# A change to a kernel

A Trainium2 kernel in raw Bass. Each change is traced through the code before it is run; then its result is given, and at the end why.

## The inputs

From the reference program:

~~~python
kernel_name = 'mk_early_fusion_d1_tok_img1024_r4_d3165b'
~~~

The reference program's inputs, by name, type and shape:

~~~text
x: float32 [8, 512, 256, 4]
txt: float32 [8, 128, 256]
L0_tok_weight: float32 [256, 4]
L0_tok_weighted_sum: float32 [256, 256]
L0_attn_W_Q: float32 [16, 64, 256]
L0_attn_b_Q: float32 [16, 64]
L0_attn_W_K: float32 [16, 64, 256]
L0_attn_b_K: float32 [16, 64]
L0_attn_W_V: float32 [16, 64, 256]
L0_attn_b_V: float32 [16, 64]
L0_attn_W_O: float32 [16, 256, 64]
L0_attn_b_O: float32 [256]
L0_ffn_w_gate: float32 [768, 256]
L0_ffn_w_up: float32 [768, 256]
L0_ffn_w_down: float32 [256, 768]
~~~

## The kernel

This version passes the check below. Parts that the changes do not touch are left out, as marked.

~~~python
import concourse.bass as bass
from concourse import mybir
from contextlib import ExitStack
F32, F16, I16, U16 = mybir.dt.float32, mybir.dt.float16, mybir.dt.int16, mybir.dt.uint16
I32, U32 = mybir.dt.int32, mybir.dt.uint32
ALU = mybir.AluOpType
ACT = mybir.ActivationFunctionType
AX = mybir.AxisListType
RMAX = bass.bass_isa.ReduceOp.max
B = 8
T_IMG, T_TXT = 512, 128
T = T_IMG + T_TXT
TT = T // 128
HT = T // 2
D = 256
KT = D // 128
DC = 4
HEADS, DH = 16, 64
HD = HEADS * DH
PAIRS = HEADS // 2
F = 768
FT = F // 128
BLK = 32
NBLK = FT * D // BLK
LN_EPS = 1e-5
QMAX16, QMAX4 = 32767.0, 7.0
W_SCALE = 8.0
M_UNIT = 32768.0
RING = 4
LEAD = 3
GC = 1024
NG = FT * B * T // GC
DT = 4
ND = B * TT // DT
class Ready:
    def __init__(self, eng, sem, base=0):
        self.eng, self.sem, self.base, self.n = eng, sem, base, 0
    def __call__(self, ins, wait=True):
        self.n += 1
        ins.then_inc(self.sem, 1)
        if wait:
            self.eng.wait_ge(self.sem, self.base + self.n)
def build(nc, xT, txt, ws, wb, wq, wk, wv, wo, bq, bk, bv, bo, w_up, w_gate, w_down, out):
    ctx = ExitStack()
    with ctx:
        sem = lambda name: ctx.enter_context(nc.semaphore(name))
# ... lines 47 to 49 left out
        def place(name, shape, dt, where=None):
            where = at if where is None else where
            n = mybir.dt.size(dt)
            for k in shape[1:]:
                n *= k
            t = nc.alloc_sbuf_tensor_at(name, shape, dt, offset=where[0])
            where[0] += -(-n // 32) * 32
            assert where[0] <= end, (name, where[0])
            return t
# ... lines 59 to 87 left out
        XB = 2 * KT * T
        x_at = at[0]
        X = place("X", [128, B * XB], F16)
# ... lines 91 to 111 left out
        v_all = place("v_all", [128, TT, HD], F32, a)
        qA = [place(f"qA{i}", [128, 2, T], F16, a) for i in range(2)]
        qB = [place(f"qB{i}", [128, 2, T], F16, a) for i in range(2)]
        kA = [place(f"kA{i}", [128, 2, T], F16, a) for i in range(2)]
        kB = [place(f"kB{i}", [128, 2, T], F16, a) for i in range(2)]
        v_pair = [place(f"v_pair{i}", [128, TT, 128], F32, a) for i in range(2)]
        probs = place("probs", [128, RING, 2, HT], F32, a)
        psum_p = place("psum_p", [128, 2, T], F32, a)
        o_raw = place("o_raw", [128, T], F32, a)
        inv = place("inv", [128, HT], F32, a)
# ... lines 122 to 127 left out
        G = place("G", [128, FT, B * T], F32, a)
# ... lines 129 to 149 left out
        ps = ctx.enter_context(nc.psum_tensor("ps", [128, 8, 512], F32))
        work = [ps[:, 0:2, :], ps[:, 2:4, :]]
        score = [ps[:, 4, 0:HT], ps[:, 5, 0:HT]]
        av = ps[:, 6:8, 0:HT]
        v_bank = [ps[:, 4:6, :], ps[:, 6:8, :]]
        h_dram = nc.dram_tensor("h_scratch", [B, TT, 128, D], F32, kind="Internal").ap()
        u_dram = nc.dram_tensor("u_scratch", [128, FT * B * T], F32, kind="Internal").ap()
        S_SCORE, S_OUT, S_X, S_XI, S_U, S_UM, S_G, S_GM, S_T, S_TM, S_O, S_OM, S_Y, S_TMP, S_RED, S_ALL = (
# ... lines 158 to 170 left out
        work_full = [sem("work0_full"), sem("work1_full")]
        work_free = [sem("work0_free"), sem("work1_free")]
        score_ready, prob_ready, av_done, av_saved = sem("score_ready"), sem("prob_ready"), sem("av_done"), sem("av_saved")
        sum_done, q_hi_ready, k_hi_ready = sem("sum_done"), sem("q_hi_ready"), sem("k_hi_ready")
        prep_chain, qk_ready, nmax_ready, row_chain = sem("prep_chain"), sem("qk_ready"), sem("nmax_ready"), sem("row_chain")
        unit_ready, v_staged = sem("unit_ready"), sem("v_staged")
        v_free, v_projected, v_copied = sem("v_free"), sem("v_projected"), sem("v_copied")
        o_hi_ready, o_lo_ready = sem("o_hi_ready"), sem("o_lo_ready")
        h_loaded, h2_stored, xn2_ready, x2_max = sem("h_loaded"), sem("h2_stored"), sem("xn2_ready"), sem("x2_max")
        red_ready, red_done, scales_ready, scale_chain = sem("red_ready"), sem("red_done"), sem("scales_ready"), sem("scale_chain")
        xh_ready, xl_ready, xq_chain = sem("xh_ready"), sem("xl_ready"), sem("xq_chain")
        unit_done, unit_copied, unit_max, u_stored = sem("unit_done"), sem("unit_copied"), sem("unit_max"), [sem(f"u_stored{i}") for i in range(4)]
        gq_ready, sg_ready, sq_ready, p_ready, p_max = sem("gq_ready"), sem("sg_ready"), sem("sq_ready"), sem("p_ready"), sem("p_max")
# ... lines 184 to 187 left out
        out_stored = [sem("out_stored0"), sem("out_stored1")]
        def n_prob(S, u, h):
            return 20 * (S + 1) + 2 * u + h + 1
        def n_av(S, u):
            return 10 * (S + 1) + u + 1
        def n_sum(S, u, h=1):
            half, j = divmod(u, TT)
            return 16 * (S + 1) + half * 8 + (max(j, 1) - 1) * 2 + h + 1
        def back(S, u, n):
            return (S, u - n) if u >= n else (S - 1, u - n + 10)
        START = [("Q", 0, 0), ("K", 0, 1)] + [("max", k, (1 + k) % 2) for k in range(10)] + [("row", 0, 1), ("Q", 1, 0), ("K", 1, 1)]
        TAIL = [("sum", 0, 0), ("inv", 0, 0), ("O", 0, 1), ("O", 1, 0), ("O", 2, 1), ("O", 3, 0), ("O", 4, 1),
                ("L", 0, 0), ("L", 1, 1), ("L", 2, 0), ("L", 3, 1), ("L", 4, 0)]
        def counted(order, x, upto=None):
            n = 0
            for name, k, y in order:
                n += x == y
                if (name, k) == upto:
                    break
            return n
        def slot_base(x, b, s, last=False):
            per_slot = 8 if x == 0 else 7
            per_batch = 8 * per_slot + counted(TAIL, x) - (2 if x == 0 else 0)
            skipped = (0 if s < 7 else (1 if s == 7 else (7 if x == 0 else 8))) if last else 0
            return counted(START, x) + per_batch * b + per_slot * s - skipped
        def n_work(b, s, use, i=0, last=False):
            first = isinstance(s, int) and s == 0
            no_max = isinstance(s, int) and (s == 8 or last and s == 7)
            if use == "sum":
                return 0, slot_base(0, b, s, last) - 1
            if use == "inv":
                return 0, slot_base(0, b, s, last) + (0 if no_max else 2)
            if use == "max":
                if i % 2:
                    return 0, slot_base(0, b, s, last) + (i + 1) // 2 - (1 if i < 4 and not first else 0)
                return 1, slot_base(1, b, s, last) + i // 2 + 1
            if use == "row":
                return 1, slot_base(1, b, s, last) + 6
            if use == "Q":
                return 0, slot_base(0, b, s, last) + 6
            return 1, slot_base(1, b, s, last) + 7
        def n_tail(b, last, use, i):
            x = {(name, k): y for name, k, y in TAIL}[use, i]
            return x, slot_base(x, b, 8, last) + counted(TAIL, x, (use, i)) - (2 if x == 0 else 0)
        def n_start(use, i=0):
            x = {(name, k): y for name, k, y in START}[use, i]
            return x, counted(START, x, (use, i))
        def slots(body, b, last):
            eng = body.eng
            body(b, 0, 0, False)
            with eng.Fori(0, 2) as g:
                body(b, 1 + 2 * g, 1, False)
                body(b, 2 + 2 * g, 0, False)
            body(b, 5, 1, last)
            body(b, 6, 0, last)
            body(b, 7, 1, last)
        block = ctx.enter_context(nc.Block())
        @block.sync
        def _(sp):
# ... lines 247 to 268 left out
            for k in range(4):
                sp.wait_ge(u_stored[k], 16 * (B * (2 if k < 2 else 1)))
            sp.wait_ge(xl_ready, B)
            for k in range(2):
# ... lines 273 to 286 left out
        def _(pool):
            pool.memset(ident[:, :], 0.0).then_inc(const_ready, 1)
            pool.memset(ident16[:, :], 0.0).then_inc(const_ready, 1)
            pool.wait_ge(const_ready, 2)
            for m in (ident, ident16):
                pool.affine_select(out=m[:, :], in_=m[:, :], compare_op=ALU.not_equal, fill=1.0, base=0,
                                   pattern=[[-1, 128]], channel_multiplier=1).then_inc(ident_ready, 1)
            pool.wait_ge(amax_ready, 1)
            pool.partition_all_reduce(amax_all[:, 0:7], amax[:, 0:7], 128, RMAX).then_inc(amax_reduced, 1)
            bo_b = bo_row[:, :].unsqueeze(1).to_broadcast([128, TT, D])
            pool.wait_ge(bias_loaded, 96)
            with pool.Fori(0, B) as b:
                pool.wait_ge(xn_ready, TT * (b + 1))
                hb = h_all[:, bass.ds(b * TT, TT), :]
                pool.tensor_tensor(hb, hb, bo_b, ALU.add).then_inc(bo_added, 1)
                pool.wait_ge(bo_added, b + 1)
                pool.dma_start(h_dram[bass.ds(b, 1)].rearrange("a j p d -> p (a j) d"), hb).then_inc(h_stored, 16)
            pool.wait_ge(h_stored, 16 * B)
            pool.wait_ge(work_full[0], 1)
            pool.sem_inc(sum_done, 16)
            def stage_v(S, pair, par):
                pool.wait_ge(av_done, 10 * S)
                pool.sem_inc(v_free, 1)
                nc.gpsimd.tensor_copy(v_pair[par][:, :, :], v_all[:, :, bass.ds(pair * 128, 128)]).then_inc(v_staged, 1)
            def pool_slot(b, s, par, last):
                S = 8 * b + s
                if isinstance(s, int) and s == 0:
                    pool.wait_ge(v_copied, TT * (b + 1))
                    stage_v(S, 0, 0)
                for half in range(2):
                    if half == 1 and not (isinstance(s, int) and s == 7):
                        stage_v(S + 1, s + 1, 1 - par)
                    for j in range(1, TT):
                        for h in range(2):
                            u = half * TT + j
                            dst = psum_p[:, h, half * HT:(half + 1) * HT]
                            pool.wait_ge(prob_ready, n_prob(S, u, h))
                            if j == 1:
                                if half == 0 and h == 0:
                                    sb = b - 1 if (isinstance(s, int) and s == 0) else b
                                    ss = 8 if (isinstance(s, int) and s == 0) else s
                                    x, n = n_work(sb, ss, "sum", last=last and ss != 8)
                                    pool.wait_ge(work_full[0], n)
                                src = probs[:, (10 * par + u - 1) % RING, h, :]
                            else:
                                pool.wait_ge(sum_done, n_sum(S, u - 1, h))
                                src = dst
                            pool.tensor_tensor(dst, src, probs[:, (10 * par + u) % RING, h, :], ALU.add).then_inc(sum_done, 1)
            pool_slot.eng = pool
            with pool.Fori(0, B - 1) as b:
                slots(pool_slot, b, False)
            slots(pool_slot, B - 1, True)
            for k in range(4):
                pool.wait_ge(red_ready, k + 1)
                width = 2 if k == 1 else 1
                pool.partition_all_reduce(sc[:, 18 + 2 * k:18 + 2 * k + width], sc[:, 26:26 + width], 128, RMAX).then_inc(red_done, 1)
        @block.tensor
        def _(pe):
            mm = nc.tensor.matmul
            def tok(b, i):
                pe.wait_ge(x_loaded[i], 16 * (b + 1))
                pe.wait_ge(h_copied, 4 * b + i + 1)
                for n in range(KT * DC):
                    k, d = divmod(n, DC)
                    last = mm(ps[:, i, 0:D], xbuf[i][:, k, d, :], w2[:, k, d, :], start=n == 0, stop=n == KT * DC - 1)
                last.then_inc(tok_done, 1)
            def xn_transposes(b):
                for i in range(TT):
                    pe.wait_ge(xn_ready, TT * b + i + 1)
                    pe.wait_ge(x_lo_ready, TT * b + (1 if i == 4 else 0))
                    for k in range(KT):
                        last = nc.tensor.transpose(ps[:, 4 + i % 4, k * 128:(k + 1) * 128], xn[:, i, k * 128:(k + 1) * 128], ident[:, :])
                    last.then_inc(xt_done, 1)
# ... lines 360 to 386 left out
            with pe.Fori(B - LEAD, B) as b:
                xn_transposes(b)
            def use(where, fill):
                x, n = where
                pe.wait_ge(work_free[x], n - 1)
                fill(work[x]).then_inc(work_full[x], 1)
            def project(wi, bb, pair):
                def fill(w):
                    n = 0
                    for k in range(KT):
                        for wt, xs in ((w_hi[wi], (0, 1)), (w_lo[wi], (0,))):
                            lhsT = wt[:, k, bass.ds(pair * 128, 128)]
                            for xp in xs:
                                for half in range(2):
                                    last = mm(w[:, half, 0:HT], lhsT, X[:, bass.ds(bb * XB + (xp * KT + k) * T + half * HT, HT)],
                                              start=n < 2, stop=n >= 10)
                                    n += 1
                    return last
                return fill
            def project_v(bb, j):
                if j > 1:
                    pe.wait_ge(v_copied, TT * bb + j - 1)
                n = 0
                for k in range(KT):
                    for xp, wt in ((0, w_hi[2]), (0, w_lo[2]), (1, w_hi[2])):
                        lhsT = X[:, bass.ds(bb * XB + (xp * KT + k) * T + j * 128, 128)]
                        for c in range(2):
                            last = mm(v_bank[j % 2][:, c, :], lhsT, wt[:, k, c * 512:(c + 1) * 512], start=n < 2, stop=n >= 10)
                            n += 1
                last.then_inc(v_projected, 1)
            def max_tile(par, i):
                def fill(w):
                    t, h = divmod(i, 2)
                    for half in range(2):
                        last = mm(w[:, half, 0:HT], qA[par][:, h, t * 128:(t + 1) * 128], kA[par][:, h, half * HT:(half + 1) * HT],
                                  start=True, stop=True)
                    return last
                return fill
            def max_row(w):
                flat = w.rearrange("p a n -> p (a n)")
                for h in range(2):
                    for t in range(TT):
                        last = mm(flat[64 + 32 * h:65 + 32 * h, t * 128:(t + 1) * 128], nmax16[:, 2 * t + h:2 * t + h + 1], ident16[:, :],
                                  start=True, stop=True)
                return last
            def sum_rows(w):
                for i in range(4):
                    h, half = divmod(i, 2)
                    last = mm(w[32 * i:32 * i + 32, 0, 0:HT], ones[:, :], psum_p[:, h, half * HT:(half + 1) * HT], start=True, stop=True)
                return last
            def spread_inv(w):
                for half in range(2):
                    for h in range(2):
                        row = 32 * (2 * h + half)
                        last = mm(w[64 * h:64 * h + 64, half, 0:HT], ident[:, row:row + 1].to_broadcast([128, DH]), inv[:, :], start=True, stop=True)
                return last
            def out_tile(j):
                def fill(w):
                    n = 0
                    for p in range(PAIRS):
                        for ot, wt in ((o_hi, wo_hi), (o_hi, wo_lo), (o_lo, wo_hi)):
                            last = mm(w[:, 0, 0:D], ot[:, p, j * 128:(j + 1) * 128], wt[:, p, :], start=n == 0, stop=n == 3 * PAIRS - 1)
                            n += 1
                    return last
                return fill
            def xn2_tile(j):
                def fill(w):
                    for k in range(KT):
                        last = nc.tensor.transpose(w[:, 0, k * 128:(k + 1) * 128], xn2[:, j, k * 128:(k + 1) * 128], ident[:, :])
                    return last
                return fill
            def pe_slot(b, s, par, last):
                S = 8 * b + s
                nxt = not (last and isinstance(s, int) and s == 7)
                ahead = nxt and not (last and isinstance(s, int) and s == 6)
                finish = not (isinstance(s, int) and s == 0)
                other = 1 - par
                if finish:
                    pe.wait_ge(work_free[1], n_work(b, s - 1, "row", last=last)[1])
                def attend(u):
                    half, j = divmod(u, TT)
                    if u == 0:
                        pe.wait_ge(v_staged, S + 1)
                        pe.wait_ge(av_saved, S)
                    pe.wait_ge(prob_ready, n_prob(S, u, 1))
                    for h in range(2):
                        last = mm(av[64 * h:64 * h + 64, half, :], v_pair[par][:, j, 64 * h:64 * h + 64],
                                  probs[:, (10 * par + u) % RING, h, :], start=j == 0, stop=j == TT - 1)
                    last.then_inc(av_done, 1)
                def maximum_of(i):
                    if nxt and 0 <= i < 10:
                        use(n_work(b, s, "max", i, last), max_tile(other, i))
                if not finish:
                    pe.wait_ge(v_copied, TT * (b + 1))
                for u in range(10):
                    half, j = divmod(u, TT)
                    for h in range(2):
                        pe.wait_ge(prob_ready, n_prob(*back(S, u, 1), h))
                        mm(score[h], kA[par][:, h, j * 128:(j + 1) * 128], qA[par][:, h, half * HT:(half + 1) * HT], start=True, stop=False)
                        mm(score[h], kB[par][0:65, h, j * 128:(j + 1) * 128], qB[par][0:65, h, half * HT:(half + 1) * HT],
                           start=False, stop=True).then_inc(score_ready, 1)
                    if u == 0 and finish:
                        pe.wait_ge(sum_done, 16 * (S + 1))
                        use(n_work(b, s, "sum", last=last), sum_rows)
                    if u == 3 and nxt:
                        pe.wait_ge(qk_ready, S + 2)
                    maximum_of(2 * (u - 3))
                    if u == 9 and nxt:
                        pe.wait_ge(nmax_ready, S + 2)
                        use(n_work(b, s, "row", last=last), max_row)
                    if u:
                        attend(u - 1)
                    maximum_of(2 * (u - 3) + 1)
                    if u == 4 and finish:
                        use(n_work(b, s, "inv", last=last), spread_inv)
                if ahead:
                    use(n_work(b, s, "Q", last=last), project(0, b + (s + 2) // 8, (s + 2) % 8))
                attend(9)
                if ahead:
                    use(n_work(b, s, "K", last=last), project(1, b + (s + 2) // 8, (s + 2) % 8))
            pe_slot.eng = pe
            def pe_tail(b, last):
                if not last:
                    project_v(b + 1, 0)
                pe.wait_ge(sum_done, 16 * (8 * b + 9))
                use(n_tail(b, last, "sum", 0), sum_rows)
                if not last:
                    pe.wait_ge(av_saved, 8 * (b + 1))
                    project_v(b + 1, 1)
                use(n_tail(b, last, "inv", 0), spread_inv)
                if not last:
                    project_v(b + 1, 2)
                pe.wait_ge(o_lo_ready, 8 * (b + 1))
                for i in range(TT):
                    use(n_tail(b, last, "O", i), out_tile(i))
                if not last:
                    project_v(b + 1, 3)
                    project_v(b + 1, 4)
                for i in range(TT):
                    pe.wait_ge(xn2_ready, TT * b + i + 1)
                    use(n_tail(b, last, "L", i), xn2_tile(i))
# ... lines 528 to 536 left out
            pe.wait_ge(qk_ready, 1)
            for i in range(10):
                use(n_start("max", i), max_tile(0, i))
            pe.wait_ge(nmax_ready, 1)
            use(n_start("row"), max_row)
            use(n_start("Q", 1), project(0, 0, 1))
            use(n_start("K", 1), project(1, 0, 1))
            with pe.Fori(0, B - 1) as b:
                slots(pe_slot, b, False)
                pe_tail(b, False)
            slots(pe_slot, B - 1, True)
            pe_tail(B - 1, True)
            pe.sem_inc(unit_done, 2 * FT)
            pe.sem_inc(y_done, DT)
            pe.wait_ge(work_free[0], n_tail(B - 1, True, "L", 4)[1])
            pe.wait_ge(work_free[1], n_tail(B - 1, True, "L", 3)[1])
            with pe.Fori(0, B // 2) as bb:
                for par in range(2):
# ... lines 555 to 587 left out
        def _(act):
# ... lines 589 to 601 left out
            def copy_h(b):
                for i in range(4):
                    act.wait_ge(tok_done, 4 * b + i + 1)
                    fn(h_all[:, bass.ds(b * TT + i, 1), :].rearrange("p a d -> p (a d)"), ps[:, i, 0:D], ACT.Copy).then_inc(h_copied, 1)
            def split_x(b):
                for i in range(TT):
                    act.wait_ge(xt_done, TT * b + i + 1)
                    dst = X[:, bass.ds(b * XB, KT * T)].rearrange("p (k t) -> p k t", k=KT)[:, :, i * 128:(i + 1) * 128]
                    fn(dst, ps[:, 4 + i % 4, 0:D].rearrange("p (k t) -> p k t", k=KT), ACT.Copy).then_inc(x_hi_ready, 1)
            act.sem_inc(h_copied, 4)
            with act.Fori(0, LEAD) as b:
                copy_h(b)
            act.wait_ge(wmul_ready, 1)
            for i in range(4):
                dst = w_hi[i][:, :, :].rearrange("p k n -> p (k n)") if i < 3 else wo_hi[:, :, :].rearrange("p k n -> p (k n)")
                fn(dst, w_raw[i][:, :], ACT.Copy, scale=wmul[:, i:i + 1]).then_inc(w_hi_ready, 1)
            for w in range(3):
                for g in range(2):
# ... lines 620 to 622 left out
                    for m in range(2):
# ... lines 624 to 626 left out
                        else:
                            dst = ffn_hi[w][:, :].rearrange("p (f n) -> p f n", n=D)[:, 3 * g:3 * g + 3, m * 128:(m + 1) * 128]
                            src = ps[:, bank + m, 0:384].rearrange("p (f n) -> p f n", n=128)
                        fn(dst, src, ACT.Copy, scale=wmul[:, 4 + w:5 + w]).then_inc(ffn_hi_ready, 1)
            act.wait_ge(w_lo_ready, 4)
            with act.Fori(0, B - LEAD) as b:
# ... lines 633 to 638 left out
            act.sem_inc(prob_ready, 20)
            def hi_part(dst, wi, sem_hi, where, P, pair, par):
                x, n = where
                act.wait_ge(work_full[x], n)
                for h in range(2):
                    fn(dst[par][0:64, h, :].rearrange("p (a n) -> p a n", a=2), work[x][64 * h:64 * h + 64, :, 0:HT], ACT.Identity,
                       bias=b_scaled[64 * h:64 * h + 64, wi, bass.ds(pair, 1)]).then_inc(sem_hi, 1)
            def move_rows(where, par):
                x, n = where
                act.wait_ge(work_full[x], n)
                for h in range(2):
                    flat = work[x].rearrange("p a n -> p (a n)")
                    ins = fn(qB[par][64:65, h, :], flat[64 + 32 * h:65 + 32 * h, 0:T], ACT.Copy)
                    ins.then_inc(work_free[x] if h else row_chain, 1)
            def copy_v(bb, j):
                act.wait_ge(v_projected, TT * bb + j + 1)
                fn(v_all[:, j, :], v_bank[j % 2].rearrange("p a n -> p (a n)"), ACT.Copy).then_inc(v_copied, 1)
            def o_high(b, s, last):
                act.wait_ge(work_free[0], n_work(b, s, "inv", last=last)[1])
                act.wait_ge(work_full[1], slot_base(1, b, 0) - 2)
                fn(o_hi[:, bass.ds(s - 1, 1), :].rearrange("p a t -> p (a t)"), o_norm[:, :], ACT.Identity,
                   bias=b_scaled[:, 2, bass.ds(s - 1, 1)]).then_inc(o_hi_ready, 1)
            def act_slot(b, s, par, last):
                S = 8 * b + s
                nxt = not (last and isinstance(s, int) and s == 7)
                ahead = nxt and not (last and isinstance(s, int) and s == 6)
                finish = not (isinstance(s, int) and s == 0)
                other = 1 - par
                for u in range(10):
                    act.wait_ge(av_done, n_av(*back(S, u, RING)))
                    act.wait_ge(sum_done, n_sum(*back(S, u, RING)))
                    for h in range(2):
                        act.wait_ge(score_ready, 20 * S + 2 * u + h + 1)
                        fn(probs[:, (10 * par + u) % RING, h, :], score[h], ACT.Exp, scale=S_SCORE).then_inc(prob_ready, 1)
                    if u == 0 and nxt and finish:
                        hi_part(kA, 1, k_hi_ready, n_work(b, s - 1, "K"), S + 1, (s + 1) % 8, other)
                    if u == 5 and finish:
                        o_high(b, s, last)
                if nxt:
                    move_rows(n_work(b, s, "row", last=last), other)
                if ahead:
                    hi_part(qA, 0, q_hi_ready, n_work(b, s, "Q", last=last), S + 2, (s + 2) % 8, par)
                act.wait_ge(av_done, n_av(S, 9))
                fn(o_raw[:, :].rearrange("p (a n) -> p a n", a=2), av, ACT.Copy).then_inc(av_saved, 1)
            act_slot.eng = act
            def act_tail(b, last):
                if not last:
                    hi_part(kA, 1, k_hi_ready, n_work(b, 7, "K"), 8 * b + 9, 1, 1)
                    act.wait_ge(v_staged, 8 * (b + 1))
                    copy_v(b + 1, 0)
                    copy_v(b + 1, 1)
                o_high(b, 8, last)
                if not last:
                    for j in range(2, TT):
                        copy_v(b + 1, j)
                for i in range(TT):
                    x, n = n_tail(b, last, "L", i)
                    act.wait_ge(work_full[x], n)
                    dst = X32[:, bass.ds(b * (XB // 2), KT * T)].rearrange("p (k t) -> p k t", k=KT)[:, :, i * 128:(i + 1) * 128]
                    fn(dst, work[x][:, 0, 0:D].rearrange("p (k t) -> p k t", k=KT), ACT.Copy).then_inc(work_free[x], 1)
            hi_part(qA, 0, q_hi_ready, n_start("Q", 0), 0, 0, 0)
            hi_part(kA, 1, k_hi_ready, n_start("K", 0), 0, 0, 0)
            for j in range(TT):
                copy_v(0, j)
            move_rows(n_start("row"), 0)
            hi_part(qA, 0, q_hi_ready, n_start("Q", 1), 1, 1, 1)
            hi_part(kA, 1, k_hi_ready, n_start("K", 1), 1, 1, 1)
            with act.Fori(0, B - 1) as b:
                slots(act_slot, b, False)
                act_tail(b, False)
            slots(act_slot, B - 1, True)
            act_tail(B - 1, True)
            act.wait_ge(h2_stored, 16 * B)
            with act.Fori(0, B) as b:
                for n in range(2 * FT):
# ... lines 714 to 716 left out
                    if w == 0:
                        act.wait_ge(u_stored[f % 4], 16 * (b * (2 if f % 4 < 2 else 1) + f // 4))
                        act.wait_ge(unit_max, 12 * b + (n - 7 if n >= 8 else 0))
                        dst = ubuf[f % 4][:, :]
                    else:
                        dst = G[:, f, bass.ds(b * T, T)]
                    fn(dst.rearrange("p (a n) -> p a n", a=2), src, ACT.Copy).then_inc(unit_copied, 1)
            act.wait_ge(scales_ready, 2)
            fn(warm[:, :], ones[:, 0:1], ACT.Sigmoid)
            with act.Fori(0, NG // 2) as c:
                for k in range(2):
                    n = 2 * c + k
                    act.wait_ge(p_ready, n + 1)
                    fn(gq[k][:, :], Gf[:, bass.ds(n * GC, GC)], ACT.Copy, scale=S_GM).then_inc(gq_ready, 1)
                    act.wait_ge(gq_ready, n + 1)
                    fn(sg[k][:, :], gq[k][:, :], ACT.Sigmoid, scale=S_G).then_inc(sg_ready, 1)
            act.wait_ge(scales_ready, 3)
            with act.Fori(0, NG // 2) as c:
                for k in range(2):
                    n = 2 * c + k
                    act.wait_ge(t_ready, n + 1)
                    fn(tq[k][:, :], Gf[:, bass.ds(n * GC, GC)], ACT.Copy, scale=S_TM).then_inc(tq_ready, 1)
                    act.wait_ge(u_loaded[k], 16 * (c + 1))
                    fn(uq[k][:, :], uin[k][:, :], ACT.Copy, scale=S_UM).then_inc(uq_ready, 1)
            od = out.rearrange("b (j p) d -> (b j) p d", p=128)
            with act.Fori(0, ND // 2) as c:
# ... lines 743 to 748 left out
        def _(dve):
# ... lines 750 to 757 left out
            for i in range(3):
                step(v.tensor_reduce(amax[:, i:i + 1], w_raw[i][:, :], op=ALU.max, axis=AX.X, apply_absolute_value=True), wait=False)
            dve.wait_ge(wo_loaded, 16)
            step(v.tensor_reduce(amax[:, 3:4], w_raw[3][:, :], op=ALU.max, axis=AX.X, apply_absolute_value=True), wait=False)
            dve.wait_ge(bias_loaded, 96)
            step(v.tensor_reduce(bmax[:, :], b_raw[:, :, :], op=ALU.max, axis=AX.X, apply_absolute_value=True), wait=False)
            dve.wait_ge(ffn_w_loaded, 48)
            for i in range(3):
                step(v.tensor_reduce(blk_max[:, i, :], ffn_raw[i][:, :].rearrange("p (n c) -> p n c", c=BLK), op=ALU.max, axis=AX.X,
                                     apply_absolute_value=True), wait=i == 2)
            step(v.tensor_reduce(amax[:, 4:7], blk_max[:, :, :], op=ALU.max, axis=AX.X))
            v.scalar_tensor_tensor(amax[:, 0:3], bmax[:, :], 1.0 / 16, amax[:, 0:3], ALU.mult, ALU.max).then_inc(amax_ready, 1)
            dve.wait_ge(amax_reduced, 1)
            step(v.tensor_scalar(amax_all[:, 0:7], amax_all[:, 0:7], 1e-30, None, ALU.max))
# ... lines 772 to 808 left out
            NORM = 2 + 3 + 12
# ... lines 810 to 830 left out
            def normalise(dst, src, ready):
                for j in range(TT):
                    v.tensor_scalar(dst[:, j, :], src(j), bn2[:, j, 0:1], rs[:, 0, j:j + 1], ALU.subtract, ALU.mult).then_inc(ready, 1)
# ... lines 834 to 850 left out
            for par in range(2):
                v.memset(kB[par][64:65, :, :], M_UNIT).then_inc(unit_ready, 1)
            def low_part(Pq, where, wi, par, pair):
                x, n = where
                hi, sem_hi = ((qA, q_hi_ready), (kA, k_hi_ready))[wi]
                dst, rows = ((qA, slice(64, 128)), (kB, slice(0, 64)))[wi]
                for h in range(2):
                    bias = b_second if h else b_scaled
                    dve.wait_ge(sem_hi, 2 * Pq + h + 1)
                    ins = v.scalar_tensor_tensor(dst[par][rows, h, :].rearrange("p (a n) -> p a n", a=2), work[x][64 * h:64 * h + 64, :, 0:HT],
                                                 bias[0:64, wi, bass.ds(pair, 1)],
                                                 hi[par][0:64, h, :].rearrange("p (a n) -> p a n", a=2), ALU.add, ALU.subtract)
                    ins.then_inc(work_free[x] if h else prep_chain, 1)
                if wi == 0:
                    v.tensor_copy(qB[par][0:64, :, :], qA[par][0:64, :, :]).then_inc(prep_chain, 1)
                else:
                    v.tensor_copy(kA[par][64:128, :, :], kA[par][0:64, :, :]).then_inc(qk_ready, 1)
            def low_parts(Pq, where_q, where_k, par, pair):
                low_part(Pq, where_q, 0, par, pair)
                low_part(Pq, where_k, 1, par, pair)
            def maximum(where, i):
                x, n = where
                dve.wait_ge(work_full[x], n)
                v.tensor_reduce(nmax[:, i:i + 1], work[x][:, :, 0:HT], op=ALU.max, axis=AX.XY, negate=True).then_inc(work_free[x], 1)
            def to_unit(last_where):
                x, n = last_where
                dve.wait_ge(work_free[x], n)
                v.tensor_scalar(nmax16[:, :], nmax[:, :], 1.0 / M_UNIT, None, ALU.mult).then_inc(nmax_ready, 1)
            def invert_sums(b, s, last):
                x, n = n_work(b, s, "sum", last=last)
                dve.wait_ge(work_full[x], n)
                v.reciprocal(inv[:, :], work[x][:, 0, 0:HT]).then_inc(work_free[x], 1)
            def scale_output(b, s, last):
                x, n = n_work(b, s, "inv", last=last)
                dve.wait_ge(work_full[x], n)
                dve.wait_ge(av_saved, 8 * b + s)
                dve.wait_ge(o_lo_ready, 8 * b + s - 1)
                v.tensor_tensor(o_norm[:, :].rearrange("p (a n) -> p a n", a=2), o_raw[:, :].rearrange("p (a n) -> p a n", a=2),
                                work[x][:, :, 0:HT], ALU.mult).then_inc(work_free[x], 1)
            def o_low(b, s):
                dve.wait_ge(o_hi_ready, 8 * b + s)
                one = lambda t: t[:, bass.ds(s - 1, 1), :].rearrange("p a t -> p (a t)")
                v.scalar_tensor_tensor(one(o_lo), o_norm[:, :], b_scaled[:, 2, bass.ds(s - 1, 1)], one(o_hi), ALU.add, ALU.subtract).then_inc(o_lo_ready, 1)
            def dve_slot(b, s, par, last):
                S = 8 * b + s
                nxt = not (last and isinstance(s, int) and s == 7)
                zero = isinstance(s, int) and s == 0
                other = 1 - par
                if nxt and not zero:
                    low_part(S + 1, n_work(b, s - 1, "Q"), 0, other, (s + 1) % 8)
                if not zero:
                    invert_sums(b, s, last)
                if nxt and not zero:
                    low_part(S + 1, n_work(b, s - 1, "K"), 1, other, (s + 1) % 8)
                if not nxt:
                    scale_output(b, s, last)
                if nxt:
                    for i in range(10):
                        maximum(n_work(b, s, "max", i, last), i)
                        if i == 3 and not zero:
# ... lines 911 to 915 left out
                    o_low(b, s)
            dve_slot.eng = dve
            def dve_tail(b, last):
                if not last:
                    low_part(8 * b + 9, n_work(b, 7, "Q"), 0, 1, 1)
                invert_sums(b, 8, last)
                if not last:
                    low_part(8 * b + 9, n_work(b, 7, "K"), 1, 1, 1)
                scale_output(b, 8, last)
                o_low(b, 8)
                dve.wait_ge(h_loaded, 16 * (b + 1))
                for i in range(TT):
                    x, n = n_tail(b, last, "O", i)
                    dve.wait_ge(work_full[x], n)
                    v.scalar_tensor_tensor(h2[:, i, :], work[x][:, 0, 0:D], S_OUT, h2[:, i, :], ALU.mult, ALU.add).then_inc(work_free[x], 1)
                x, n = n_tail(b, last, "O", TT - 1)
                dve.wait_ge(work_free[x], n)
                row_stats(B + b, lambda j: h2[:, j, :])
                dve.wait_ge(work_full[0], slot_base(0, b, 0))
                normalise(xn2, lambda j: h2[:, j, :], xn2_ready)
                dve.wait_ge(xn2_ready, TT * (b + 1))
                v.tensor_reduce(xmax[:, bass.ds(b, 1)], xn2[:, :, :], op=ALU.max, axis=AX.XY, apply_absolute_value=True).then_inc(x2_max, 1)
            low_parts(0, n_start("Q", 0), n_start("K", 0), 0, 0)
            for i in range(10):
                maximum(n_start("max", i), i)
            to_unit(n_start("max", 9))
            low_parts(1, n_start("Q", 1), n_start("K", 1), 1, 1)
            with dve.Fori(0, B - 1) as b:
                slots(dve_slot, b, False)
                dve_tail(b, False)
            slots(dve_slot, B - 1, True)
            dve_tail(B - 1, True)
            scale_link = Ready(dve, scale_chain)
            def tensor_max(k, parts):
                for n, p in enumerate(parts):
                    ins = v.tensor_reduce(sc[:, 26 + n:27 + n], p, op=ALU.max, axis=AX.X)
                    if n < len(parts) - 1:
                        scale_link(ins, wait=False)
                ins.then_inc(red_ready, 1)
                dve.wait_ge(red_done, k + 1)
                return [sc[:, 18 + 2 * k + n:19 + 2 * k + n] for n in range(len(parts))]
            def quant_scale(top, unit, scale, mult):
                scale_link(v.tensor_scalar(S_TMP, top, unit, 1.0 / QMAX16, ALU.mult, ALU.mult))
                scale_link(v.tensor_scalar(scale, S_TMP, 1e-12, None, ALU.max))
                scale_link(v.reciprocal(S_ALL, scale))
                ins = v.tensor_scalar(mult, S_ALL, unit, None, ALU.mult)
                return ins
# ... lines 963 to 967 left out
            for x, k in ((0, 4), (1, 3)):
                dve.wait_ge(work_free[x], n_tail(B - 1, True, "L", k)[1])
            def quantise_x(b, par):
                dve.wait_ge(xl_ready, b)
                dve.wait_ge(unit_done, 2 * FT * b)
                v.tensor_scalar(xq[:, :], X32[:, bass.ds(b * (XB // 2), KT * T)], S_XI, None, ALU.mult).then_inc(xq_chain, 1)
                dve.wait_ge(xq_chain, b + 1)
                flat = lambda t: t[par][:, :, :].rearrange("p k t -> p (k t)")
                v.tensor_copy(flat(xh), xq[:, :]).then_inc(xh_ready, 1)
                dve.wait_ge(xh_ready, b + 1)
                v.tensor_tensor(flat(xl), xq[:, :], flat(xh), ALU.subtract).then_inc(xl_ready, 1)
            def unit_maxima(b, ns):
                for n in ns:
                    f, w = divmod(n, 2)
                    dve.wait_ge(unit_copied, 2 * FT * b + n + 1)
                    src, dst = (ubuf[f % 4][:, :], umax) if w == 0 else (G[:, f, bass.ds(b * T, T)], gmax)
                    v.tensor_reduce(dst[:, bass.ds(b * FT + f, 1)], src, op=ALU.max, axis=AX.X, apply_absolute_value=True).then_inc(unit_max, 1)
            quantise_x(0, 0)
            with dve.Fori(0, B // 2 - 1) as bb:
# ... lines 987 to 1003 left out
            with dve.Fori(0, NG // 2) as c:
                for k in range(2):
# ... lines 1006 to 1012 left out
                    dve.wait_ge(p_ready, n + 3)
                    v.tensor_reduce(pmax[:, bass.ds(n, 1)], g, op=ALU.max, axis=AX.X, apply_absolute_value=True).then_inc(p_max, 1)
            dve.wait_ge(p_max, NG)
            top, = tensor_max(2, [pmax[:, :]])
# ... lines 1017 to 1034 left out
            def quantise_o(n, k):
                dve.wait_ge(ol_ready, n)
                dve.wait_ge(y_done, DT * n)
                v.tensor_scalar(oq[:, :, :], G[:, :, bass.ds(n * DT * 128, DT * 128)], S_OM, None, ALU.mult).then_inc(oq_ready, 1)
                dve.wait_ge(oq_ready, n + 1)
                v.tensor_copy(oh[k][:, :, :], oq[:, :, :]).then_inc(oh_ready, 1)
                dve.wait_ge(oh_ready, n + 1)
                v.tensor_tensor(ol[k][:, :, :], oq[:, :, :], oh[k][:, :, :], ALU.subtract).then_inc(ol_ready, 1)
            def results(n, c, k):
                dve.wait_ge(hin_loaded[k], 16 * (c + 1))
                dve.wait_ge(out_stored[k], 16 * c)
                for j in range(DT):
                    dve.wait_ge(y_done, DT * (n + 1) + j + 1)
                    v.scalar_tensor_tensor(yout[k][:, j, :], ps[:, 4 * k + j, 0:D], S_Y, hin[k][:, j, :], ALU.mult, ALU.add).then_inc(y_ready, 1)
# ... lines 1049 to 1057 left out
def kernel(**inputs):
# ... lines 1059 to 1082 left out
    args = [nc.dram_tensor(k, v.shape, mybir.dt.from_np(v.dtype), kind="ExternalInput").ap() for k, v in arrays.items()]
    out = nc.dram_tensor("out", (B, T, D), F32, kind="ExternalOutput").ap()
# ... lines 1085 to 1088 left out
~~~

## The check

Each version is built for the chip and then run in the instruction-level simulator with its race detector on. The run must end, and the outputs must be finite and agree with the reference within bounds. A version can fail by a data race, a semaphore race, a deadlock, NaN or inf, wrong values, a read of memory that it has not written, or a refusal by the build. The simulator fills memory that was never written with NaN and refuses most reads of bytes that still belong to an earlier tile.

## Change 1, to the kernel above

~~~diff
--- before.py
+++ after.py
@@ -174,7 +174,7 @@
         sum_done, q_hi_ready, k_hi_ready = sem("sum_done"), sem("q_hi_ready"), sem("k_hi_ready")
         prep_chain, qk_ready, nmax_ready, row_chain = sem("prep_chain"), sem("qk_ready"), sem("nmax_ready"), sem("row_chain")
         unit_ready, v_staged = sem("unit_ready"), sem("v_staged")
-        v_free, v_projected, v_copied = sem("v_free"), sem("v_projected"), sem("v_copied")
+        v_projected, v_copied = sem("v_projected"), sem("v_copied")
         o_hi_ready, o_lo_ready = sem("o_hi_ready"), sem("o_lo_ready")
         h_loaded, h2_stored, xn2_ready, x2_max = sem("h_loaded"), sem("h2_stored"), sem("xn2_ready"), sem("x2_max")
         red_ready, red_done, scales_ready, scale_chain = sem("red_ready"), sem("red_done"), sem("scales_ready"), sem("scale_chain")
@@ -195,7 +195,7 @@
             return 16 * (S + 1) + half * 8 + (max(j, 1) - 1) * 2 + h + 1
         def back(S, u, n):
             return (S, u - n) if u >= n else (S - 1, u - n + 10)
-        START = [("Q", 0, 0), ("K", 0, 1)] + [("max", k, (1 + k) % 2) for k in range(10)] + [("row", 0, 1), ("Q", 1, 0), ("K", 1, 1)]
+        START = [("Q", 0, 0), ("K", 0, 1)] + [("max", k, (1 + k) % 2) for k in range(10)] + [("row", 0, 1), ("Q", 1, 0)]
         TAIL = [("sum", 0, 0), ("inv", 0, 0), ("O", 0, 1), ("O", 1, 0), ("O", 2, 1), ("O", 3, 0), ("O", 4, 1),
                 ("L", 0, 0), ("L", 1, 1), ("L", 2, 0), ("L", 3, 1), ("L", 4, 0)]
         def counted(order, x, upto=None):
@@ -208,7 +208,7 @@
         def slot_base(x, b, s, last=False):
             per_slot = 8 if x == 0 else 7
             per_batch = 8 * per_slot + counted(TAIL, x) - (2 if x == 0 else 0)
-            skipped = (0 if s < 7 else (1 if s == 7 else (7 if x == 0 else 8))) if last else 0
+            skipped = (0 if s < 7 else (1 - x if s == 7 else 7)) if last else 0
             return counted(START, x) + per_batch * b + per_slot * s - skipped
         def n_work(b, s, use, i=0, last=False):
             first = isinstance(s, int) and s == 0
@@ -220,12 +220,12 @@
             if use == "max":
                 if i % 2:
                     return 0, slot_base(0, b, s, last) + (i + 1) // 2 - (1 if i < 4 and not first else 0)
-                return 1, slot_base(1, b, s, last) + i // 2 + 1
+                return 1, slot_base(1, b, s, last) + i // 2 + 2
             if use == "row":
-                return 1, slot_base(1, b, s, last) + 6
+                return 1, slot_base(1, b, s, last) + 7
             if use == "Q":
                 return 0, slot_base(0, b, s, last) + 6
-            return 1, slot_base(1, b, s, last) + 7
+            return 1, slot_base(1, b, s, last) + 1
         def n_tail(b, last, use, i):
             x = {(name, k): y for name, k, y in TAIL}[use, i]
             return x, slot_base(x, b, 8, last) + counted(TAIL, x, (use, i)) - (2 if x == 0 else 0)
@@ -304,18 +304,9 @@
             pool.wait_ge(h_stored, 16 * B)
             pool.wait_ge(work_full[0], 1)
             pool.sem_inc(sum_done, 16)
-            def stage_v(S, pair, par):
-                pool.wait_ge(av_done, 10 * S)
-                pool.sem_inc(v_free, 1)
-                nc.gpsimd.tensor_copy(v_pair[par][:, :, :], v_all[:, :, bass.ds(pair * 128, 128)]).then_inc(v_staged, 1)
             def pool_slot(b, s, par, last):
                 S = 8 * b + s
-                if isinstance(s, int) and s == 0:
-                    pool.wait_ge(v_copied, TT * (b + 1))
-                    stage_v(S, 0, 0)
                 for half in range(2):
-                    if half == 1 and not (isinstance(s, int) and s == 7):
-                        stage_v(S + 1, s + 1, 1 - par)
                     for j in range(1, TT):
                         for h in range(2):
                             u = half * TT + j
@@ -455,28 +446,28 @@
                         last = nc.tensor.transpose(w[:, 0, k * 128:(k + 1) * 128], xn2[:, j, k * 128:(k + 1) * 128], ident[:, :])
                     return last
                 return fill
+            def attend(S, par, u):
+                half, j = divmod(u, TT)
+                if u == 0:
+                    pe.wait_ge(v_staged, S + 1)
+                    pe.wait_ge(av_saved, S)
+                pe.wait_ge(prob_ready, n_prob(S, u, 1))
+                for h in range(2):
+                    last = mm(av[64 * h:64 * h + 64, half, :], v_pair[par][:, j, 64 * h:64 * h + 64],
+                              probs[:, (10 * par + u) % RING, h, :], start=j == 0, stop=j == TT - 1)
+                last.then_inc(av_done, 1)
             def pe_slot(b, s, par, last):
                 S = 8 * b + s
                 nxt = not (last and isinstance(s, int) and s == 7)
                 ahead = nxt and not (last and isinstance(s, int) and s == 6)
                 finish = not (isinstance(s, int) and s == 0)
                 other = 1 - par
-                if finish:
-                    pe.wait_ge(work_free[1], n_work(b, s - 1, "row", last=last)[1])
-                def attend(u):
-                    half, j = divmod(u, TT)
-                    if u == 0:
-                        pe.wait_ge(v_staged, S + 1)
-                        pe.wait_ge(av_saved, S)
-                    pe.wait_ge(prob_ready, n_prob(S, u, 1))
-                    for h in range(2):
-                        last = mm(av[64 * h:64 * h + 64, half, :], v_pair[par][:, j, 64 * h:64 * h + 64],
-                                  probs[:, (10 * par + u) % RING, h, :], start=j == 0, stop=j == TT - 1)
-                    last.then_inc(av_done, 1)
                 def maximum_of(i):
                     if nxt and 0 <= i < 10:
                         use(n_work(b, s, "max", i, last), max_tile(other, i))
-                if not finish:
+                if finish:
+                    pe.wait_ge(work_free[1], n_work(b, s - 1, "row", last=last)[1])
+                else:
                     pe.wait_ge(v_copied, TT * (b + 1))
                 for u in range(10):
                     half, j = divmod(u, TT)
@@ -485,27 +476,30 @@
                         mm(score[h], kA[par][:, h, j * 128:(j + 1) * 128], qA[par][:, h, half * HT:(half + 1) * HT], start=True, stop=False)
                         mm(score[h], kB[par][0:65, h, j * 128:(j + 1) * 128], qB[par][0:65, h, half * HT:(half + 1) * HT],
                            start=False, stop=True).then_inc(score_ready, 1)
-                    if u == 0 and finish:
+                    if u == 0 and nxt:
+                        use(n_work(b, s, "K", last=last), project(1, b + (s + 1) // 8, (s + 1) % 8))
+                    if u == 1 and finish:
                         pe.wait_ge(sum_done, 16 * (S + 1))
                         use(n_work(b, s, "sum", last=last), sum_rows)
                     if u == 3 and nxt:
                         pe.wait_ge(qk_ready, S + 2)
                     maximum_of(2 * (u - 3))
-                    if u == 9 and nxt:
+                    if u == 5 and finish:
+                        use(n_work(b, s, "inv", last=last), spread_inv)
+                    if u >= 2:
+                        attend(S, par, u - 2)
+                    elif finish:
+                        attend(S - 1, other, 8 + u)
+                    maximum_of(2 * (u - 3) + 1)
+                    if u == 8 and nxt:
                         pe.wait_ge(nmax_ready, S + 2)
                         use(n_work(b, s, "row", last=last), max_row)
-                    if u:
-                        attend(u - 1)
-                    maximum_of(2 * (u - 3) + 1)
-                    if u == 4 and finish:
-                        use(n_work(b, s, "inv", last=last), spread_inv)
                 if ahead:
                     use(n_work(b, s, "Q", last=last), project(0, b + (s + 2) // 8, (s + 2) % 8))
-                attend(9)
-                if ahead:
-                    use(n_work(b, s, "K", last=last), project(1, b + (s + 2) // 8, (s + 2) % 8))
             pe_slot.eng = pe
             def pe_tail(b, last):
+                attend(8 * b + 7, 1, 8)
+                attend(8 * b + 7, 1, 9)
                 if not last:
                     project_v(b + 1, 0)
                 pe.wait_ge(sum_done, 16 * (8 * b + 9))
@@ -540,7 +534,6 @@
             pe.wait_ge(nmax_ready, 1)
             use(n_start("row"), max_row)
             use(n_start("Q", 1), project(0, 0, 1))
-            use(n_start("K", 1), project(1, 0, 1))
             with pe.Fori(0, B - 1) as b:
                 slots(pe_slot, b, False)
                 pe_tail(b, False)
@@ -658,6 +651,13 @@
                 act.wait_ge(work_full[1], slot_base(1, b, 0) - 2)
                 fn(o_hi[:, bass.ds(s - 1, 1), :].rearrange("p a t -> p (a t)"), o_norm[:, :], ACT.Identity,
                    bias=b_scaled[:, 2, bass.ds(s - 1, 1)]).then_inc(o_hi_ready, 1)
+            def save_output(S):
+                act.wait_ge(av_done, n_av(S, 9))
+                fn(o_raw[:, :].rearrange("p (a n) -> p a n", a=2), av, ACT.Copy).then_inc(av_saved, 1)
+            def stage_v(S, pair, par):
+                act.wait_ge(av_done, 10 * S)
+                act.wait_ge(v_copied, TT * (S // 8 + 1))
+                fn(v_pair[par][:, :, :], v_all[:, :, bass.ds(pair * 128, 128)], ACT.Copy).then_inc(v_staged, 1)
             def act_slot(b, s, par, last):
                 S = 8 * b + s
                 nxt = not (last and isinstance(s, int) and s == 7)
@@ -670,20 +670,22 @@
                     for h in range(2):
                         act.wait_ge(score_ready, 20 * S + 2 * u + h + 1)
                         fn(probs[:, (10 * par + u) % RING, h, :], score[h], ACT.Exp, scale=S_SCORE).then_inc(prob_ready, 1)
-                    if u == 0 and nxt and finish:
-                        hi_part(kA, 1, k_hi_ready, n_work(b, s - 1, "K"), S + 1, (s + 1) % 8, other)
-                    if u == 5 and finish:
+                    if u == 0 and nxt:
+                        hi_part(kA, 1, k_hi_ready, n_work(b, s, "K", last=last), S + 1, (s + 1) % 8, other)
+                    if u == 1 and finish:
+                        save_output(S - 1)
+                    if u == 4 and not (isinstance(s, int) and s == 7):
+                        stage_v(S + 1, s + 1, other)
+                    if u == 6 and finish:
                         o_high(b, s, last)
-                if nxt:
-                    move_rows(n_work(b, s, "row", last=last), other)
+                    if u == 8 and nxt:
+                        move_rows(n_work(b, s, "row", last=last), other)
                 if ahead:
                     hi_part(qA, 0, q_hi_ready, n_work(b, s, "Q", last=last), S + 2, (s + 2) % 8, par)
-                act.wait_ge(av_done, n_av(S, 9))
-                fn(o_raw[:, :].rearrange("p (a n) -> p a n", a=2), av, ACT.Copy).then_inc(av_saved, 1)
             act_slot.eng = act
             def act_tail(b, last):
+                save_output(8 * b + 7)
                 if not last:
-                    hi_part(kA, 1, k_hi_ready, n_work(b, 7, "K"), 8 * b + 9, 1, 1)
                     act.wait_ge(v_staged, 8 * (b + 1))
                     copy_v(b + 1, 0)
                     copy_v(b + 1, 1)
@@ -691,6 +693,7 @@
                 if not last:
                     for j in range(2, TT):
                         copy_v(b + 1, j)
+                    stage_v(8 * (b + 1), 0, 0)
                 for i in range(TT):
                     x, n = n_tail(b, last, "L", i)
                     act.wait_ge(work_full[x], n)
@@ -700,9 +703,9 @@
             hi_part(kA, 1, k_hi_ready, n_start("K", 0), 0, 0, 0)
             for j in range(TT):
                 copy_v(0, j)
+            stage_v(0, 0, 0)
             move_rows(n_start("row"), 0)
             hi_part(qA, 0, q_hi_ready, n_start("Q", 1), 1, 1, 1)
-            hi_part(kA, 1, k_hi_ready, n_start("K", 1), 1, 1, 1)
             with act.Fori(0, B - 1) as b:
                 slots(act_slot, b, False)
                 act_tail(b, False)
@@ -898,10 +901,10 @@
                 other = 1 - par
                 if nxt and not zero:
                     low_part(S + 1, n_work(b, s - 1, "Q"), 0, other, (s + 1) % 8)
+                if nxt:
+                    low_part(S + 1, n_work(b, s, "K", last=last), 1, other, (s + 1) % 8)
                 if not zero:
                     invert_sums(b, s, last)
-                if nxt and not zero:
-                    low_part(S + 1, n_work(b, s - 1, "K"), 1, other, (s + 1) % 8)
                 if not nxt:
                     scale_output(b, s, last)
                 if nxt:
@@ -919,8 +922,6 @@
                 if not last:
                     low_part(8 * b + 9, n_work(b, 7, "Q"), 0, 1, 1)
                 invert_sums(b, 8, last)
-                if not last:
-                    low_part(8 * b + 9, n_work(b, 7, "K"), 1, 1, 1)
                 scale_output(b, 8, last)
                 o_low(b, 8)
                 dve.wait_ge(h_loaded, 16 * (b + 1))
@@ -939,7 +940,7 @@
             for i in range(10):
                 maximum(n_start("max", i), i)
             to_unit(n_start("max", 9))
-            low_parts(1, n_start("Q", 1), n_start("K", 1), 1, 1)
+            low_part(1, n_start("Q", 1), 0, 1, 1)
             with dve.Fori(0, B - 1) as b:
                 slots(dve_slot, b, False)
                 dve_tail(b, False)
~~~

### Trace

1. Hunks in order.
- `v_free` is dropped.
- `START` loses `("K", 1, 1)`. `slot_base` skips `1 - x` at s=7 and 7 at s=8. `n_work` on `work[1]` gives K +1, max `i//2 + 2`, row +7.
- Pool loses `stage_v` (`v_pair`, `v_all`, `v_staged`).
- PE: `attend` gets arguments and lags by two. K projection moves to u=0, sum to u=1, inv to u=5, row to u=8. The tail gains attends 8 and 9. The prologue loses `use(n_start("K", 1), ...)`.
- ACT gains `save_output` and `stage_v`, and moves the kA part, the rows and `o_high`.
- DVE takes the K low part in the same slot. Its prologue keeps only Q of unit 1.

2. Do the `work[1]` counts agree? START on 1: K0, max 0,2,4,6,8, row = 7. A slot issues K (u=0), five even maxima (u=3..7), row (u=8) = 7. Slot 0, b=0: K=8, max0=9, max8=13, row=14; the formulas give 7+1, 7+0+2, 7+4+2, 7+7. Last batch: slot 6 keeps K because `nxt` holds, so nothing is missing at s=7. Slot 7 issues none of 7, so s=8 skips 7. These agree.

3. `work[0]`: START = Q0, five odd maxima, Q1 = 7. Slot 0 issues five maxima and Q = 6, reaching 13. Slot 1 base is 15; sum = 14, max1 = 15, max3 = 16, inv = 17, max5 = 18, Q = 21. The PE order is sum (u=1), max1 (u=3), max3 (u=4), inv (u=5, before max5), then max5, max7, max9, Q. It matches. Last slot 7 has only sum and inv, and one Q is absent in slot 6: skips 1 and 7. These agree.

4. Does the lagged attend starve the probs ring? ACT at u=4 waits `n_av(S,0)`, and PE issues attend 0 at its u=2. ACT at u=2 and u=3 needs attends 8 and 9 of S-1, issued at PE u=0 and u=1. Attend 0 waits `av_saved >= S`, given by `save_output(S-1)` after ACT's u=1 exps, which needs only attend 9 at PE u=1. There is no cycle.

5. Could the `av` read collide with the next group in banks 6 and 7? `pe.wait_ge(av_saved, S)` comes before attend 0, and ACT waits `n_av(S,9)` first. In the tail, `project_v(b+1, 1)` writes banks 6,7 after `av_saved >= 8(b+1)`, and `project_v(b+1, 0)` writes banks 4,5 after attend 9 has waited the final exps. Closed. `o_raw` is rewritten only after `o_high` of the previous slot waited `work_free[0]` at inv, which is `scale_output`'s own increment.

6. Is `v_pair` safe from ACT? `stage_v(S+1, ..)` waits `av_done >= 10(S+1)`, which is `n_av(S-1, 9)`, the last reader of that parity. `v_copied` is waited as `TT*(S//8+1)`; S=8 gives 10, after batch 1's copies. Overwriting `v_all` waits `v_staged >= 8(b+1)`, all eight stages. SBUF to SBUF copies are legal on ScalarE. The removed Pool block fed nothing else.

7. Is kA/kB reuse ordered? At ACT u=0 of slot S, `score_ready >= 20*S + 2` is met only after all scores of S-1, the last readers of `kA[other]`. DVE writes kB after `k_hi_ready`. `max_tile` waits `qk_ready >= S+2`; slot 0 gets 2 from `low_part(1, .., 1, ..)` within the slot. DVE reaches that before `invert_sums`, whose PE partner comes at u=1, after K at u=0. No cycle appears.

8. Who orders row 64 of qB? It is written by `move_rows`: `fn(qB[par][64:65, h, :], ...)`, with `work_free[x] if h else row_chain`. It is read by the second score matmul, `qB[par][0:65, h, ...]`. For s ≥ 1, PE executes `pe.wait_ge(work_free[1], n_work(b, s - 1, "row", last=last)[1])`. Slot 0 takes the `else` and waits only `v_copied`. For b ≥ 1 the tail uses of `work[1]` wait for the earlier row: O0 on `work[1]` waits n-1, which is the row of slot 7 that feeds par 0. Closed for b ≥ 1.

9. That leaves slot 0 of b=0. The PE prologue ends with `use(n_start("row"), max_row)` and `use(n_start("Q", 1), project(0, 0, 1))`. `n_start("row")` is (1, 7), so that use waits `work_free[1] >= 6`, that is, the previous maximum. `n_start("Q", 1)` is (0, 7), so it waits `work_free[0] >= 6`, DVE's max9. Neither waits for ACT's move of the row, which raises `work_free[1]` to 7. The removed use of K1 was (1, 8) and waited `work_free[1] >= 7`; that was the wait on the row.

10. Is there another path to the move? PE in slot 0 waits `v_copied >= 5`. ACT issues `copy_v(0, 0..4)`, then `stage_v(0, 0, 0)`, and only then `move_rows(n_start("row"), 0)`, so the copies come before the move. Next is `prob_ready >= n_prob(-1, 9, h)` = 19 or 20, met by `act.sem_inc(prob_ready, 20)`, also earlier. Then the score matmuls read `qB[0][0:65, 0, 0:320]`. The next `work[1]` use is K at (1, 8), placed after both u=0 scores. `k_hi_ready` and `qk_ready` bear on unit 0's projections, before the row. No semaphore carries the move to the first scores.

11. Could timing make it harmless? PE has twelve matmuls of 320 columns between `max_row` and the score; ACT must see `work_full[1] >= 7` and run two 640-element copies. The Trainium skill describes engines as independent and ordered only by semaphores, so an early finish would be luck. The write and read of `qB[0][64:65]` stay unordered either way. If the read wins, row 64 has not been filled by this move and the bytes may be stale or unwritten, but the unordered pair exists on every schedule.

12. Remaining places: `o_high`'s `slot_base(1, b, 0) - 2` still marks O4 of the previous batch, since the last two `work[1]` uses are L1 and L3. `sum_rows` at u=1 still precedes Pool's overwrite of `psum_p`, which waits the same `work_full[0]` number. Part of `dve_slot` (lines 911 to 915) is left out; nothing in the finding depends on it.

13. The counts and ring deadlines close. The fault met first is the prologue: removing K1 removes PE's only wait on the maxima row of unit 0, so the first scores read `qB[0]` row 64 unordered with ScalarE's write. The forecast is a data race report, with an unwritten read as the less likely first symptom.

Verdict before the run: it fails with a data race (chance of passing: 6 in 100).

### Result

The version failed with a data race.

~~~text
RaceCondition: Single-core race (core 0)
WRITE(qB0_112) without proper synchronization with prior op READ(qB0_112) which is PE instruction #500, but this WRITE is only synchronized with PE instructions through #486.
Prior Instruction I-1935 :  PE Matmult out=[dt.float32@ps_set+2048:[[4096, 128], [1, 320]]] in=[dt.float16@qB0_112_set:[[1280, 65], [1, 320]], dt.float16@kB0_116_set:[[1280, 65], [1, 128]]] start_tensor_calc=False stop_tensor_calc=True tile_size=(128, 128) tile_position=(0, 0)  update:S[score_ready]++1
Current Instruction I-6190 : ACT Activation wait:S[work1_full]>=7 out=[dt.float16@qB0_112_set+81920:[[1280, 1], [1, 640]]] in=[dt.float32@ps_set+263168:[[4096, 1], [1, 640]], 0, 1, 0] func=ActivationFunctionType.Copy  update:S[row_chain]++1
~~~

## Trying a fix

Steps 9 and 10 found this: PE #500 reads `qB0_112` with partition 64, while ACT's `I-6190`, behind `work1_full` >= 7, writes that row. PE needs `work_free[1]` at 7 before slot 0. The prologue alone lacks this wait; later batches have it.

~~~diff
--- before.py
+++ after.py
@@ -535,4 +535,5 @@
             use(n_start("row"), max_row)
             use(n_start("Q", 1), project(0, 0, 1))
+            pe.wait_ge(work_free[1], n_start("row")[1])
             with pe.Fori(0, B - 1) as b:
                 slots(pe_slot, b, False)
~~~

`n_start("row")[1]` is 7, reached by the second copy of `move_rows`, so both rows are complete before any score. ACT reaches that copy without slot 0, so no cycle forms; the next increment of `work_free[1]` follows K, issued after the wait. The recounted slots agree. The remaining risk is a later race or deadlock that the first one hid, perhaps involving left-out lines. Chance of passing: 87 in 100.

The patched version passed the check.

The pass confirms that waiting for `work_free[1]` at 7 closes the reported race, with no second fault showing in the simulator; it was not run on a chip. The patch cures the fault and keeps every part of the change. It gives up only a possible overlap: the `kA` score and head 0's scores now also wait for head 1's row.

## Why change 1 failed

Two engines are ordered only by a semaphore, as the Trainium skill's overview says, so a read of `qB` row 64 needs a wait that covers ScalarE's copy, by its own increment or by that of a later ScalarE copy, as `work_free[1]` at 7 does for head 0's row. Before the change, `use(n_start("K", 1), ...)` supplied it as a side effect: to take `work[1]` again, it waited until both copies of the row had left that buffer. On a chip too, the unpatched scores may take row 64 before the maxima arrive; whether timing would hide it there is not run.

The trace in hindsight. The outcome was reached by the right cause. Steps 9 and 10 decided it and hold. The result confirms the ordering gap and shows the read recorded before the write; step 11's possible unwritten read was not the first report. The patched version's pass supports steps 2 to 8 on counts, ring and staging in the simulator. No step of the finding rested on left-out lines.

To carry over. When a prologue step is dropped from a ring of work buffers, list what its implicit "previous use freed" wait also guarded, and check the first loop trip, where the in-loop wait is skipped.
